# A change to a kernel

A Trainium2 kernel in raw Bass. Each change is traced through the code before it is run; then its result is given, and at the end why.

## The inputs

From the reference program:

~~~python
kernel_name = 'mk_adaln_ffn_d2_seqx_r8_6ee376'
~~~

The reference program's inputs, by name, type and shape:

~~~text
x: float32 [32, 128, 128]
fside_BxS_0: float32 [32, 128]
cond_1024: float32 [32, 128]
L0_cond_coeffs: float32 [3, 3, 3]
L0_ffn_Wg: float32 [128, 8]
L0_ffn_bg: float32 [8]
L0_ffn_W1: float32 [8, 128, 256]
L0_ffn_b1: float32 [8, 256]
L0_ffn_W2: float32 [8, 256, 128]
L0_ffn_b2: float32 [8, 128]
L1_cond_Wx: float32 [128, 128]
L1_cond_Wh: float32 [128, 128]
L1_cond_b: float32 [128]
L1_ffn_ln_scale: float32 [128]
L1_ffn_ln_bias: float32 [128]
L1_ffn_gate_w: float32 [8, 128]
L1_ffn_Wg: float32 [8, 128, 256]
L1_ffn_Wu: float32 [8, 128, 256]
L1_ffn_Wd: float32 [8, 256, 128]
L1_ffn_sWg: float32 [128, 256]
L1_ffn_sWu: float32 [128, 256]
L1_ffn_sWd: float32 [256, 128]
~~~

## The kernel

This version passes the check below. Parts that the changes do not touch are left out, as marked.

~~~python
from contextlib import ExitStack
import concourse.bass as bass
from concourse import mybir
ALU = mybir.AluOpType
ACT = mybir.ActivationFunctionType
F32 = mybir.dt.float32
F32R = mybir.dt.float32r
I32 = mybir.dt.int32
U32 = mybir.dt.uint32
AX_X = mybir.AxisListType.X
P = 128
B, T, D = 32, 128, 128
E, HID, TOPK = 8, 256, 2
NC = HID // P
STEPS = 16
BLK = STEPS * B
TOK = T * B
NB = TOK // BLK
NT = BLK // P
GROUP = 2
NG, GT = NB // GROUP, GROUP * NT
TEMP = 5.0
EPS0, EPS1, LN_EPS = 1e-9, 1e-5, 1e-5
NEG = -3.0e38
ROW_GATE, ROW_LNS, ROW_LNB, ROW_CB, ROW_H0 = 0, 8, 9, 10, 32
SPLIT = 6
ALL_SLOTS, FULL_SLOTS = TOPK * TOK // P + E - 1, 40
assert FULL_SLOTS <= TOPK * SPLIT * BLK // P - (E - 1)
SLOTS = ALL_SLOTS, FULL_SLOTS, ALL_SLOTS - FULL_SLOTS
SHARED_SLOTS = NT
READ = 4
WIDE = tuple(-(-n // READ) * READ for n in SLOTS)
ROWS_AT_COL, PADS_AT_COL = WIDE, tuple(2 * n for n in WIDE)
LAYER_SLOTS = SLOTS[0], SLOTS[1] + SLOTS[2]
REGION = TOK + P
ROW = D + 2
PAD_ROWS = E * REGION
PAD_DEST = 1.0e6
ROWS_RING, OUT_RING = 18, 12
AHEAD, ACT_LAG, DOWN_LAG = 3, (3, 2), (5, 4)
STATE_RING, SILU_RING, ACT_RING = 4, 3, 4
CONSTS = {}
for _name, _size in (("ident", P), ("tri", P), ("ones", P), ("center", P), ("ramp", E), ("region", E), ("ids", GT * TOPK),
                     ("dest", max(LAYER_SLOTS)), ("full", TOK // P), ("upto", E * E), ("slot", max(WIDE)), ("power", NT), ("pad", ROW)):
    CONSTS[_name] = slice(sum(s.stop - s.start for s in CONSTS.values()),
                          sum(s.stop - s.start for s in CONSTS.values()) + _size)
CONST_COLS = CONSTS["pad"].stop
ROWS_AT, COPY_ROWS_AT, RANKS_AT, LAST_RANKS_AT = 0, (1, 2), 1, 15
PAIR_AT, SILU_AT, DOWN_AT = (((2, 3), (4, 5)), ((9, 10), (11, 12))), (4, 11), ((13, 14), (15, 15))
LOGIT1_AT, ROUTER_TANH_AT = (6, 7), 12
TURN_X1_AT, COPY_X1_AT, XP_AT = 8, 10, (13, 14)
FILL = [{s: 2 for s in range(STEPS) if s not in (TURN_X1_AT, *XP_AT)}, {1: 2}] + (NB - 3) * [{}] + [{13: 1, 14: 1}]
GAP_FILL = 14, 12
VAR_STEP = 5
def scatter_step(m):
    return 2 * STEPS + 8 + 9 * m // 5
POST_AT = {"logits": 2, "one": 3, "two": 5, "gates": 8, "rows": 9, "ranks": 11, "blocks": 14, "slots": 16}
RANKS_ROW = POST_AT["ranks"] + AHEAD - SHARED_SLOTS
SCATTER_AT, PADS_AT = range(0, 2 * NT * TOPK), 32
LOADED_TOGETHER = range(2, NB, 2)
def load_of(n):
    return n if n < 2 else n - n % 2
def b_use(n):
    return 2 * n
def step_col(s):
    return (s % 4) * P + (s // 4) * B
def ring_uses(place, size, count):
    return (count - place + size - 1) // size
def earlier(layer, place, size):
    return ring_uses(place, size, LAYER_SLOTS[0]) if layer else 0
class Chain:
    def __init__(self, eng, sem):
        self.eng, self.sem, self.n = eng, sem, 0
    def __call__(self, ins):
        self.n += 1
        ins.then_inc(self.sem, 1)
        self.eng.wait_ge(self.sem, self.n)
def constant_tables():
    import numpy as np
    p, c = np.arange(P)[:, None], np.zeros((P, CONST_COLS), np.float32)
    c[:, CONSTS["ident"]] = np.eye(P)
    c[:, CONSTS["tri"]] = p < np.arange(P)
# ... lines 83 to 85 left out
    c[:, CONSTS["region"]] = REGION * np.arange(E)
    t, k = np.divmod(np.arange(GT * TOPK), TOPK)
    c[:, CONSTS["ids"]] = t // NT * BLK + p * NT + t % NT + k * TOK
    c[:, CONSTS["dest"]] = TOPK * TOK + P * np.arange(max(LAYER_SLOTS)) + p
    c[:, CONSTS["full"]] = P * np.arange(TOK // P)
    c[:, CONSTS["upto"]] = np.tril(np.ones((E, E))).reshape(-1)
# ... lines 92 to 95 left out
def build(nc, consts, x, fside_BxS_0, cond_1024, L0_cond_coeffs, L0_ffn_Wg, L0_ffn_bg, L0_ffn_W1, L0_ffn_b1,
          L0_ffn_W2, L0_ffn_b2, L1_cond_Wx, L1_cond_Wh, L1_cond_b, L1_ffn_ln_scale, L1_ffn_ln_bias,
          L1_ffn_gate_w, L1_ffn_Wg, L1_ffn_Wu, L1_ffn_Wd, L1_ffn_sWg, L1_ffn_sWu, L1_ffn_sWd, out):
    regions = [nc.dram_tensor(f"regions{k}", (PAD_ROWS + P, ROW), F32, kind="Internal").ap() for k in range(2)]
    results = [nc.dram_tensor(f"results{k}", (TOPK * TOK + LAYER_SLOTS[k] * P, D), F32, kind="Internal").ap() for k in range(2)]
    with ExitStack() as ctx:
        def sb(name, shape, dt=F32):
            return ctx.enter_context(nc.sbuf_tensor(name, shape, dt))
        def sem(name):
            return ctx.enter_context(nc.semaphore(name))
        def by_layer(name):
            return [sem(f"{name}{k}") for k in range(2)]
        def by_part(name):
            return [sem(f"{name}{k}") for k in range(3)]
        def carve(buf, *shapes):
            at = 0
            for shape in shapes:
                size = 1
                for s in shape:
                    size *= s
                part, at = buf[:, at:at + size], at + size
                if len(shape) == 2:
                    part = part.rearrange("p (a b) -> p a b", a=shape[0])
                elif len(shape) == 4:
                    part = part.rearrange("p (a b c d) -> p a b c d", a=shape[0], b=shape[1], c=shape[2])
                yield part
        banks = ctx.enter_context(nc.psum_tensor("banks", [P, 8, BLK], F32))
# ... lines 123 to 130 left out
        def rank_ps(layer, n):
            return bank_b if layer == 0 else turned_ps[:, RANKS_ROW % 2, :] if n == NB - 1 else bank_c
# ... lines 133 to 146 left out
        hT, base = sb("hT", [P, (NB + 1) * BLK]), sb("base", [P, NB, BLK])
        parts_buf = sb("parts", [P, NB * TOPK * BLK])
        parts = parts_buf.rearrange("p (n k t) -> p n k t", n=NB, k=TOPK)
        sfac_buf, xT, hrow0 = carve(parts_buf, (3, BLK), (2, BLK), (2, GT, TOPK, ROW))
        sfac = sfac_buf[0:96, :, :]
        stream = sb("stream", [P, 3 * BLK])
        x1T, zt, z = (stream[:, k * BLK:(k + 1) * BLK] for k in range(3))
        hrow1, silu_out, gated, work = carve(first_w, (3, NT, TOPK, ROW), (2, BLK), (2, BLK), (1, 3 * BLK))
        def temporaries(d):
            buf = work[:, 0, :] if d else stream[:, :]
            return carve(buf, (E, TOK // P), (E, E), (WIDE[d], E), (3, WIDE[d]))
        state_hi, state_lo = sb("state_hi", [P, STATE_RING, P], F32R), sb("state_lo", [P, STATE_RING, P], F32R)
        rt = {k: sb("rt_" + k, [P, GT, E]) for k in ("logit", "score", "one1", "d2", "two", "mask", "rank", "pick0", "pick1")}
        rt.update({k: sb("rt_" + k, [P, GT, E + 1]) for k in ("d", "th", "num", "den", "e")})
        rs = {k: sb("rs_" + k, [P, GT]) for k in ("m1", "s1", "s2", "sum", "top", "den", "inv")}
        picks = rt["pick0"], rt["pick1"]
        unused = sb("unused", [P, 1])
        stats, moments = sb("stats", [P, NT, 6]), sb("moments", [P, NT, 2])
        var, rstd = sb("var", [P, NT]), sb("rstd", [P, NT])
        hrows = [hrow0, hrow1]
        tiles_of = GT, NT
        ids = [sb(f"ids{k}", [P, tiles_of[k], TOPK]) for k in range(2)]
        poss = [[sb(f"pos{k}{q}", [P, tiles_of[k], TOPK], U32) for q in range(2 + k)] for k in range(2)]
        pos_f = sb("pos_f", [P, GT, TOPK])
        choices, new_choices = sb("choices", [P, E]), sb("new_choices", [P, E])
        before = [sb(f"before{q}", [P, NT, E]) for q in range(2)]
# ... lines 173 to 181 left out
        (consts_in, params_in, cond_in, w1_in, w2_in, bias_in, wgu_in, wd_in, shared_in, small_in, rnn_w_in,
         parts0_in, y_out) = [
            sem(s) for s in ("consts_in", "params_in", "cond_in", "w1_in", "w2_in", "bias_in", "wgu_in", "wd_in", "shared_in",
                             "small_in", "rnn_w_in", "parts0_in", "y_out")]
        x_in = [sem(f"x_in{n}") for n in range(NB)]
        (cleared, scond_ready, sfac_ready, params_turned, pcol_copied, pcol_ready, gate1_ready, gate1_taken) = [
            sem(s) for s in ("cleared", "scond_ready", "sfac_ready", "params_turned", "pcol_copied", "pcol_ready", "gate1_ready", "gate1_taken")]
        (x_turned, x_copied, poly_ready, poly_taken, z_ready, z_turned, z_copied, logits_ready) = [
            sem(s) for s in ("x_turned", "x_copied", "poly_ready", "poly_taken", "z_ready", "z_turned", "z_copied", "logits_ready")]
        rank_ready, rank_taken = by_layer("rank_ready"), by_layer("rank_taken")
        d_ready, th_ready, chosen_ready, gates_ready, pos_ready = [
            by_layer(s) for s in ("d_ready", "th_ready", "chosen_ready", "gates_ready", "pos_ready")]
        ends_ready, table_ready, pads_done = [by_part(s) for s in ("ends_ready", "table_ready", "pads_done")]
        counted = sem("counted")
        nearly_sent, count_taken = sem("nearly_sent"), sem("count_taken")
        scattered = [[sem(f"scattered{k}{q}") for q in range(2 + k)] for k in range(2)]
        (x1_ready, x1_turned, x1_copied, rnn_ready, h_done, b_ready, b_free, var_ready, rstd_ready) = [
            sem(s) for s in ("x1_ready", "x1_turned", "x1_copied", "rnn_ready", "h_done", "b_ready", "b_free", "var_ready", "rstd_ready")]
        (pair_ready, silu_done, prod_done, down1_done, base_done, wgu_cast, wgu_split, high_ready, slot_silu) = [
            sem(s) for s in ("pair_ready", "silu_done", "prod_done", "down1_done", "base_done", "wgu_cast", "wgu_split", "high_ready", "slot_silu")]
        biased = sem("biased")
        turned, state_ready, up_ready, slot_act, act_turned, act_copied, result_ready, y_ready = [
            by_layer(s) for s in ("turned", "state_ready", "up_ready", "slot_act", "act_turned", "act_copied", "result_ready", "y_ready")]
        one_added, summed = sem("one_added"), sem("summed")
        rows_in = [sem(f"rows_in{s}") for s in range(ROWS_RING)]
        results_out = [sem(f"results_out{s}") for s in range(OUT_RING)]
        parts1_in = [sem(f"parts1_in{n}") for n in range(NB)]
        dve_chain, scatter_go = sem("dve_chain"), sem("scatter_go")
        def hcols(n, off=0, size=BLK):
            return bass.ds((n + 1) * BLK + off, size)
        def counted_after(layer, n):
            return layer and {SPLIT - 1: 1, NB - 1: 2}.get(n)
        def table_values(eng, d, at, count, most):
            return nc.values_load_multi_w_load_instructions(
                tables[d][0:1, bass.ds(at, count)], engines=[eng.engine], min_val=0, max_val=most,
                skip_runtime_bounds_check_because="the vector engine clamped the table's values")[1]
        def shared(w, part, c):
            return w[:, part * HID + c * P:part * HID + (c + 1) * P]
        x_quarters = x.rearrange("b (n q r) d -> q b n (r d)", n=NB, q=4)
        y_quarters = out.rearrange("b (n q r) d -> q b n (r d)", n=NB, q=4)
        result_rows = [r[0:TOPK * TOK, :].rearrange("(k n p r) d -> n p k (r d)", k=TOPK, n=NB, r=NT) for r in results]
        block = ctx.enter_context(nc.Block())
        @block.sync
        def _(sp):
            def load_x(first, blocks):
                for q in range(4):
                    sp.dma_start(base[q * B:(q + 1) * B, first:first + blocks, :], x_quarters[q][:, first:first + blocks, :]).then_inc(
                        x_in[first], 16)
            def finish_regions(d):
                sp.wait_ge(ends_ready[d], 1)
                for row in table_values(sp, d, PADS_AT_COL[d], E, PAD_ROWS - P):
                    sp.dma_start(regions[min(d, 1)][bass.ds(row, P), :], const["pad"]).then_inc(pads_done[d], 16)
            def slot_rows(d, middle=lambda: None):
                layer, start = min(d, 1), SLOTS[1] if d == 2 else 0
                sp.wait_ge(table_ready[d], 1)
                for j in range(SLOTS[d]):
                    if j % READ == 0:
                        first_rows = table_values(sp, d, ROWS_AT_COL[d] + j, READ, PAD_ROWS)
                    if j == 0:
                        blocks_sent = SPLIT if d == 1 else NB
                        for q, sent in enumerate(scattered[layer]):
                            sp.wait_ge(sent, 16 * TOPK * NT * ring_uses(q, 2 + layer, blocks_sent))
                        if d != 1:
                            sp.wait_ge(pads_done[d], 16 * (E + 1))
                    r = start + j
                    if r >= ROWS_RING:
                        sp.wait_ge(y_ready[layer], layer * SHARED_SLOTS + r - ROWS_RING + 1)
                    s = r % ROWS_RING
                    sp.dma_start(rows[layer][:, s, :], regions[layer][bass.ds(first_rows[j % READ], P), :]).then_inc(rows_in[s], 16)
                    if j == PADS_AT:
                        middle()
            def results_landed(layer, count):
                for s in range(OUT_RING):
                    sp.wait_ge(results_out[s], 16 * (earlier(layer, s, OUT_RING) + ring_uses(s, OUT_RING, count)))
            def load_parts(n):
                sp.dma_start(parts[:, n, :, :], result_rows[1][n]).then_inc(parts1_in[n], 16)
            def load_weights():
# ... lines 259 to 307 left out
                    sp.dma_start(y_quarters[q][:, n, :], base[q * B:(q + 1) * B, n, :]).then_inc(y_out, 16)
            sp.wait_ge(y_out, NB * 4 * 16)
        @block.gpsimd
        def _(pool):
            pool.memset(prow[:, :], 0.0).then_inc(cleared, 1)
            def factor(n, c):
                if n:
                    pool.wait_ge(poly_ready, 3 * n - c)
                src = scond[:, c, n * STEPS:(n + 1) * STEPS].rearrange("p (q r) -> p r q", q=4)
                pool.tensor_tensor(
                    sfac[:, c, :].rearrange("p (r q b) -> p r q b", r=4, q=4),
                    src.unsqueeze(3).to_broadcast([96, 4, 4, B]),
                    delta[:, :].unsqueeze(1).unsqueeze(1).to_broadcast([96, 4, 4, B]),
                    ALU.mult).then_inc(sfac_ready, 1)
            def send(layer, n, t, k):
                q = n % (2 + layer)
                pool.indirect_dma_start(regions[layer], bass.IndirectOffsetOnAxis(ap=poss[layer][q][:, t, k:k + 1], axis=0),
                                        hrows[layer][:, q, t, k, :], None).then_inc(scattered[layer][q], 16)
            def scatter0(g):
                pool.wait_ge(z_copied, GROUP * (g + 1))
                pool.wait_ge(pos_ready[0], g + 1)
                pool.sem_inc(scatter_go, 1)
                for t in range(GT):
                    if t == GT - 1 and g == NG - 1:
                        pool.sem_inc(nearly_sent, 1)
                    for k in range(TOPK):
                        send(0, g, t, k)
            def scatter1(m):
                n, i = divmod(m, NT * TOPK)
                if i == 0:
                    pool.wait_ge(b_free, b_use(n) + 1)
                    pool.wait_ge(pos_ready[1], n + 1)
                    pool.sem_inc(scatter_go, 1)
                if n < SPLIT:
                    pool.wait_ge(h_done, scatter_step(m) + 1)
                send(1, n, *divmod(i, TOPK))
            def inv_std(n):
                pool.wait_ge(var_ready, n + 1)
                pool.tensor_tensor(rstd[:, :], var[:, :], const["power"], ALU.pow).then_inc(rstd_ready, 1)
            def add_one(n):
                pool.wait_ge(parts0_in, 16 * (n + 1))
                pool.tensor_tensor(parts[:, n, 0, :], base[:, n, :], parts[:, n, 0, :], ALU.add).then_inc(one_added, 1)
            def send_result(layer, r):
                s = r % OUT_RING
                pool.wait_ge(y_ready[layer], layer * SHARED_SLOTS + r + 1)
                pool.indirect_dma_start(results[layer], bass.IndirectOffsetOnAxis(ap=y_dest[:, s:s + 1], axis=0),
                                        y_row[:, s, :], None).then_inc(results_out[s], 16)
            pool.wait_ge(scond_ready, 1)
            for n in range(GROUP):
                for c in (2, 1, 0):
# ... lines 358 to 362 left out
            for first in (0, 1, *LOADED_TOGETHER):
                pool.wait_ge(x_in[first], 4 * 16)
            for n in range(1, 4):
                add_one(n)
            m = 0
            for i in range(1, NB):
                inv_std(i - 1)
                if i + 3 < NB:
                    add_one(i + 3)
                while m < SPLIT * NT * TOPK and scatter_step(m) < STEPS * (i + 1) + VAR_STEP:
                    scatter1(m)
                    m += 1
            inv_std(NB - 1)
            for r in range(LAYER_SLOTS[1]):
                if r in SCATTER_AT:
                    scatter1(SPLIT * NT * TOPK + SCATTER_AT.index(r))
                send_result(1, r)
        @block.scalar
        def _(act):
            for a in range(3):
                act.dma_start(ypow[a * B:(a + 1) * B, 0, :], cond_1024).then_inc(cond_in, 16)
            for a in range(3):
                act.dma_start(coef[a * B:(a + 1) * B, :],
                              L0_cond_coeffs[a].rearrange("b c -> (b c)").unsqueeze(0).to_broadcast([B, 9])).then_inc(cond_in, 16)
            for a in range(1, 3):
                act.dma_start(xpow[a * B:(a + 1) * B, :], fside_BxS_0).then_inc(cond_in, 16)
            def load_tables(function):
                nc.scalar.activation(unused[:, :], pcol[:, 0:1], function)
            def copy_x(n):
                act.wait_ge(x_turned, n + 1)
                if n >= 2:
                    act.wait_ge(z_ready, n - 1)
                nc.scalar.copy(xT[:, n % 2, :], turn_x_ps).then_inc(x_copied, 1)
            def copy_z(n):
                g, half = divmod(n, GROUP)
                act.wait_ge(z_turned, n + 1)
                if g >= 2 and half == 0:
                    act.wait_ge(scattered[0][g % 2], 16 * GT * TOPK * (g // 2))
                src = bank_c.rearrange("p (t d) -> p t d", t=NT)
                for k in range(TOPK):
                    ins = nc.scalar.copy(hrow0[:, g % 2, half * NT:(half + 1) * NT, k, 0:D], src)
                ins.then_inc(z_copied, 1)
            def router_tanh(layer, n):
                act.wait_ge(d_ready[layer], n + 1)
                part = slice(0, tiles_of[layer])
                nc.scalar.activation(rt["th"][:, part, :], rt["d"][:, part, :], ACT.Tanh,
                                     scale=0.5 / (TEMP if layer == 0 else 1.0)).then_inc(th_ready[layer], 1)
            def cast_wgu(e):
                cols_e = slice(e * 2 * HID, (e + 1) * 2 * HID)
                nc.scalar.copy(wgu_hi[:, cols_e], wgu[:, cols_e]).then_inc(wgu_cast, 1)
            def copy_turned0(j):
                act.wait_ge(turned[0], j + 1)
                if j >= STATE_RING:
                    act.wait_ge(up_ready[0], j - STATE_RING + 1)
                nc.scalar.copy(state0[:, j % STATE_RING, :], turned_ps[:, j % 2, 0:P]).then_inc(state_ready[0], 1)
            def gelu(j):
                act.wait_ge(biased, j + 1)
                if j >= ACT_RING:
                    act.wait_ge(act_turned[0], j - ACT_RING + 1)
                nc.scalar.activation(act_row[:, j % ACT_RING, :], silu_row[:, j % SILU_RING, :], ACT.Gelu).then_inc(slot_act[0], 1)
            def copy_act(layer, j):
                act.wait_ge(act_turned[layer], j + 1)
                if j >= ACT_RING:
                    act.wait_ge(result_ready[layer], j - ACT_RING + 1)
                nc.scalar.copy(act_col[:, j % ACT_RING, :], act_turned_ps[:, j % 2, 0:HID]).then_inc(act_copied[layer], 1)
            def slots0():
                lag, count = ACT_LAG[0], SLOTS[0]
                for j in range(AHEAD):
                    copy_turned0(j)
                for j in range(count + lag - 1):
                    if j + AHEAD < count:
                        copy_turned0(j + AHEAD)
                    if j >= lag:
                        copy_act(0, j - lag)
                    if j < count:
                        gelu(j)
                copy_act(0, count - 1)
            def tanh_step(n, p, s):
                act.wait_ge(rnn_ready, STEPS * n + s + 1)
                nc.scalar.activation(hT[:, hcols(n, step_col(s), B)], rnn_ps[:, p, step_col(s):step_col(s) + B],
                                     ACT.Tanh, bias=pcol[:, ROW_CB:ROW_CB + 1]).then_inc(h_done, 1)
            def copy_x1(n):
                act.wait_ge(x1_turned, n + 1)
                nc.scalar.copy(x1T, bank_c).then_inc(x1_copied, 1)
            def copy_rows(n, p, k):
                if k == 0:
                    act.wait_ge(b_ready, b_use(n) + 1)
                    if n >= 3:
                        act.wait_ge(scattered[1][n % 3], 16 * NT * TOPK * (n // 3))
                ins = nc.scalar.copy(hrow1[:, n % 3, :, k, 0:D], bank_b.rearrange("p (t d) -> p t d", t=NT))
                if k == TOPK - 1:
                    ins.then_inc(b_free, 1)
            def silu(n, c):
                w = NC * n + c
                act.wait_ge(pair_ready, 2 * w + 1)
                if n:
                    act.wait_ge(prod_done, w - 1)
                nc.scalar.activation(silu_out[:, c, :], pair_ps[:, 0, :], ACT.Silu).then_inc(silu_done, 1)
            def stream_body(i, p):
                post, ahead = i > 0, i + 1 < NB
                for s in range(STEPS):
                    tanh_step(i, p, s)
                    if post:
                        if s in COPY_ROWS_AT:
# ... lines 467 to 473 left out
            def round_turned(r):
                act.wait_ge(turned[1], r + 1)
                if r == 0:
                    act.wait_ge(wgu_split, E)
                if r >= STATE_RING:
                    act.wait_ge(up_ready[1], SHARED_SLOTS + r - STATE_RING + 1)
                nc.scalar.copy(state_hi[:, r % STATE_RING, :], turned_ps[:, r % 2, 0:P]).then_inc(high_ready, 1)
            def slot_silu_of(q):
                act.wait_ge(up_ready[1], q + 1)
                if q >= SILU_RING:
                    act.wait_ge(slot_act[1], q - SILU_RING + 1)
                nc.scalar.activation(silu_row[:, q % SILU_RING, :], up_ps[:, q % 2, 0:HID], ACT.Silu).then_inc(slot_silu, 1)
            def slots1():
                last, lag, count = NB - 1, ACT_LAG[1], SHARED_SLOTS + LAYER_SLOTS[1]
                for k in range(TOPK):
                    copy_rows(last, last % 2, k)
                for q in range(count):
# ... lines 491 to 498 left out
                for q in range(count - lag, count):
                    copy_act(1, q)
            act.wait_ge(params_turned, 1)
            nc.scalar.copy(pcol[:, :], param_ps[:, 0:P]).then_inc(pcol_copied, 1)
            copy_x(0)
# ... lines 504 to 506 left out
            for g in range(NG):
# ... lines 508 to 515 left out
                if g == 1:
                    act.wait_ge(wgu_in, 32)
                if g >= NG // 2:
                    for e in range(E // 2 * (g - NG // 2), E // 2 * (g - NG // 2 + 1)):
# ... lines 520 to 527 left out
            for n in range(NB):
                act.wait_ge(summed, n + 1)
                for q in (0, 1):
                    act.dma_start(y_quarters[q][:, n, :], base[q * B:(q + 1) * B, n, :]).then_inc(y_out, 16)
        @block.vector
        def _(dve):
            link = Chain(dve, dve_chain)
            def per_tile(v, n):
                return v[:, 0:n].unsqueeze(2).to_broadcast([P, n, E])
            def per_expert(v, n):
                return v[:, :].unsqueeze(1).to_broadcast([P, n, E])
            def factor(n, c):
                dve.wait_ge(poly_ready, 3 * n - c)
                src = scond[:, c, n * STEPS:(n + 1) * STEPS].rearrange("p (q r) -> p r q", q=4)
                dve.tensor_tensor(
                    sfac[:, c, :].rearrange("p (r q b) -> p r q b", r=4, q=4),
                    src.unsqueeze(3).to_broadcast([96, 4, 4, B]),
                    delta[:, :].unsqueeze(1).unsqueeze(1).to_broadcast([96, 4, 4, B]),
                    ALU.mult).then_inc(sfac_ready, 1)
            def factors(n):
                for c in (2, 1, 0):
                    factor(n, c)
# ... lines 550 to 565 left out
            def logits0(g):
                dve.wait_ge(logits_ready, GROUP * (g + 1))
                link(dve.tensor_tensor(rt["logit"][:, :, :], logit_ps[:, 0:GT * E].rearrange("p (t e) -> p t e", e=E),
                                       per_expert(gate_b0, GT), ALU.add))
            def variance1(n, p):
                dve.wait_ge(b_free, b_use(n) + 1)
                for t in range(NT):
                    ins = dve.bn_stats(stats[:, t, :], hrow1[:, n % 3, t, 0, 0:D])
                link(ins)
                for t in range(NT):
                    ins = dve.bn_aggr(moments[:, t, :], stats[:, t, :])
                link(ins)
                dve.tensor_scalar(var[:, :], moments[:, :, 1:2].squeeze(2), LN_EPS, None, ALU.add).then_inc(var_ready, 1)
            def logits1(n):
                use = b_use(n) + 1
                dve.wait_ge(b_ready, use + 1)
                dve.wait_ge(rstd_ready, n + 1)
                logit = rt["logit"][:, 0:NT, :]
                dve.tensor_tensor(logit, bank_b[:, 0:NT * E].rearrange("p (t e) -> p t e", e=E),
                                  per_tile(rstd, NT), ALU.mult).then_inc(b_free, 1)
                dve.wait_ge(b_free, use + 1)
                link(dve.tensor_tensor(logit, logit, per_expert(gate_b1, NT), ALU.add))
            def choose_one(layer, n):
                tiles = tiles_of[layer]
                logit, score, one1, d2 = (rt[k][:, 0:tiles, :] for k in ("logit", "score", "one1", "d2"))
                d, m2 = rt["d"][:, 0:tiles, 0:E], rt["d"][:, 0:tiles, E:E + 1].squeeze(2)
                link(dve.tensor_reduce(rs["m1"][:, 0:tiles], logit, AX_X, ALU.max))
                link(dve.tensor_tensor(d, logit, per_tile(rs["m1"], tiles), ALU.subtract))
                link(dve.scalar_tensor_tensor(out=score, in0=d, scalar=0.0, in1=per_expert(const["ramp"], tiles), op0=ALU.is_ge, op1=ALU.mult))
                link(dve.tensor_reduce(rs["s1"][:, 0:tiles], score, AX_X, ALU.max))
                link(dve.tensor_tensor(one1, score, per_tile(rs["s1"], tiles), ALU.is_equal))
                link(dve.scalar_tensor_tensor(out=d2, in0=one1, scalar=NEG, in1=d, op0=ALU.mult, op1=ALU.add))
                dve.tensor_reduce(m2, d2, AX_X, ALU.max).then_inc(d_ready[layer], 1)
                dve.wait_ge(d_ready[layer], n + 1)
            def choose_two(layer, n):
                tiles = tiles_of[layer]
                score, one1, d2, two = (rt[k][:, 0:tiles, :] for k in ("score", "one1", "d2", "two"))
                link(dve.tensor_tensor(score, d2, rt["d"][:, 0:tiles, E:E + 1].to_broadcast([P, tiles, E]), ALU.is_equal))
# ... lines 604 to 616 left out
            def choose(layer, n):
                choose_one(layer, n)
                choose_two(layer, n)
            def gate_values(layer, n):
                tiles = tiles_of[layer]
                th, num, den, e = (rt[k][:, 0:tiles, :] for k in ("th", "num", "den", "e"))
                e2 = rt["e"][:, 0:tiles, E:E + 1].squeeze(2)
                dve.wait_ge(th_ready[layer], n + 1)
                link(dve.tensor_scalar(den, th, -1.0, 1.0, ALU.mult, ALU.add))
                dve.reciprocal(den, den)
                link(dve.tensor_scalar(num, th, 1.0, None, ALU.add))
                link(dve.tensor_tensor(e, num, den, ALU.mult))
                dve.tensor_scalar(rs["top"][:, 0:tiles], e2, 1.0, None, ALU.add)
                link(dve.tensor_reduce(rs["sum"][:, 0:tiles], rt["e"][:, 0:tiles, 0:E], AX_X, ALU.add))
                link(dve.scalar_tensor_tensor(out=rs["den"][:, 0:tiles], in0=rs["sum"][:, 0:tiles], scalar=(EPS0, EPS1)[layer],
                                              in1=rs["top"][:, 0:tiles], op0=ALU.mult, op1=ALU.add))
                link(dve.reciprocal(rs["inv"][:, 0:tiles], rs["den"][:, 0:tiles]))
            def gate_rows(layer, n, q):
                tiles = tiles_of[layer]
                e2, hrow = rt["e"][:, 0:tiles, E:E + 1].squeeze(2), hrows[layer][:, q, :, :, :]
                ring = 2 + layer
                if n >= ring:
                    dve.wait_ge(scattered[layer][q], 16 * tiles * TOPK * (n // ring))
                dve.tensor_copy(hrow[:, :, 0, D:D + 1].squeeze(2), rs["inv"][:, 0:tiles])
                dve.tensor_tensor(hrow[:, :, 1, D:D + 1].squeeze(2), e2, rs["inv"][:, 0:tiles], ALU.mult)
                link(dve.tensor_copy(hrow[:, :, :, D + 1:D + 2].squeeze(3), ids[layer][:, :, :]))
                dve.tensor_scalar(ids[layer][:, :, :], ids[layer][:, :, :], float(tiles * P), None, ALU.add).then_inc(gates_ready[layer], 1)
                dve.wait_ge(gates_ready[layer], n + 1)
            def gates(layer, n, q):
                gate_values(layer, n)
                gate_rows(layer, n, q)
            def positions(layer, n, q):
                tiles = tiles_of[layer]
                rank = rt["rank"][:, 0:tiles, :]
                dve.wait_ge(rank_ready[layer], n + 1)
                dve.tensor_tensor(rank, rank_ps(layer, n)[:, 0:tiles * E].rearrange("p (t e) -> p t e", e=E),
                                  per_expert(const["region"], tiles), ALU.add).then_inc(rank_taken[layer], 1)
                d = counted_after(layer, n)
                if d:
                    dve.tensor_scalar(counts[:, :], count_ps[d], 1.0 - P if d == 1 else 0.0, None, ALU.add).then_inc(count_taken, 1)
                    dve.wait_ge(count_taken, d)
                if layer == 0:
# ... lines 659 to 663 left out
                if layer == 0 and n < NG - 1:
                    dve.tensor_tensor(choices[:, :], choices[:, :], new_choices[:, :], ALU.add)
                for k in range(TOPK):
                    ins = dve.tensor_reduce(pos_f[:, 0:tiles, k:k + 1].squeeze(2), picks[k][:, 0:tiles, :], AX_X, ALU.add)
                link(ins)
                dve.tensor_copy(poss[layer][q][:, :, :], pos_f[:, 0:tiles, :]).then_inc(pos_ready[layer], 1)
            def find_ends(d):
                if d == 0:
                    dve.wait_ge(counted, 1)
                    link(dve.tensor_copy(counts[:, :], count_ps[0]))
                link(dve.tensor_tensor(ends[:, :], counts[:, :], const["region"], ALU.add))
                dve.tensor_copy(tables[d][:, PADS_AT_COL[d]:], ends[:, :]).then_inc(ends_ready[d], 1)
                dve.wait_ge(ends_ready[d], 1)
            def find_blocks(d):
# ... lines 678 to 687 left out
                if d == 1:
                    link(dve.tensor_scalar(over[:, :], ends[:, :], -float(FULL_SLOTS), 0.0, ALU.add, ALU.max))
                    link(dve.tensor_tensor(used[:, 0:E], blocks[:, :], over[:, :], ALU.subtract))
                    link(dve.tensor_scalar(used[:, 0:E], used[:, 0:E], 0.0, None, ALU.max))
                if d == 2:
                    link(dve.tensor_tensor(blocks[:, :], blocks[:, :], used[:, 0:E], ALU.add))
                    link(dve.tensor_tensor(blocks[:, :], blocks[:, :], used[:, 1:E + 1], ALU.subtract))
            def make_table(d):
# ... lines 696 to 705 left out
                if d == 2:
                    link(dve.tensor_scalar(starts, starts, used[:, 0:1], None, ALU.add))
                link(dve.tensor_scalar(slot_row, slot_e, float(REGION), None, ALU.mult))
                link(dve.scalar_tensor_tensor(out=slot_row, in0=starts, scalar=float(P), in1=slot_row, op0=ALU.mult, op1=ALU.add))
                link(dve.tensor_scalar(slot_row, slot_row, float(PAD_ROWS), None, ALU.min))
# ... lines 711 to 713 left out
            def add_bias(j, e):
                dve.wait_ge(up_ready[0], j + 1)
                if j >= SILU_RING:
                    dve.wait_ge(slot_act[0], j - SILU_RING + 1)
                dve.tensor_tensor(silu_row[:, j % SILU_RING, :], up_ps[:, j % 2, 0:HID], b1[:, bass.ds(e * HID, HID)], ALU.add).then_inc(biased, 1)
            def gate_result(layer, r, e=None):
                s, q = r % OUT_RING, layer * SHARED_SLOTS + r
                dve.wait_ge(result_ready[layer], q + 1)
                if r >= OUT_RING:
                    dve.wait_ge(results_out[s], 16 * (earlier(layer, s, OUT_RING) + r // OUT_RING))
                row, y = rows[layer][:, r % ROWS_RING, :], y_row[:, s, :]
                gate, result = row[:, D:D + 1], result_ps[:, q % 2, 0:D]
                if layer == 0:
                    link(dve.tensor_tensor(y, result, b2[:, bass.ds(e * D, D)], ALU.add))
                    result = y
                dve.tensor_tensor(y_dest[:, s:s + 1], row[:, D + 1:D + 2], const["dest"][:, r:r + 1], ALU.min)
                dve.tensor_scalar(y, result, gate, None, ALU.mult).then_inc(y_ready[layer], 1)
            def slots0():
                lag = DOWN_LAG[0]
                experts = []
                for j in range(SLOTS[0]):
                    if j % READ == 0:
                        experts = [*experts[-lag:], *table_values(dve, 0, j, READ, E - 1)]
                    k = j % READ + min(j - j % READ, lag)
                    add_bias(j, experts[k])
                    if j >= lag:
                        gate_result(0, j - lag, experts[k - lag])
                for j in range(SLOTS[0] - lag, SLOTS[0]):
                    gate_result(0, j, experts[k - (SLOTS[0] - 1 - j)])
            def sum_x1(n):
                if n == 0:
                    dve.wait_ge(x_in[0], 4 * 16)
                    dve.wait_ge(parts0_in, 16)
                    link(dve.tensor_tensor(parts[:, 0, 0, :], base[:, 0, :], parts[:, 0, 0, :], ALU.add))
                else:
                    dve.wait_ge(one_added, n)
                dve.tensor_tensor(base[:, n, :], parts[:, n, 0, :], parts[:, n, 1, :], ALU.add).then_inc(x1_ready, 1)
            def multiply(n, c):
                w = NC * n + c
                dve.wait_ge(silu_done, w + 1)
                dve.wait_ge(pair_ready, 2 * w + 2)
                if n:
                    dve.wait_ge(down1_done, w - 1)
                dve.tensor_tensor(gated[:, c, :], silu_out[:, c, :], pair_ps[:, 1, :], ALU.mult).then_inc(prod_done, 1)
            def add_shared(n, p):
                dve.wait_ge(down1_done, NC * (n + 1))
                dve.wait_ge(x1_ready, n + 1)
                block_rows = base[:, bass.ds(n, 1), :].squeeze(1)
                dve.tensor_tensor(block_rows, acc[:, p, :], block_rows, ALU.add).then_inc(base_done, 1)
# ... lines 763 to 783 left out
            def split_turned(r):
                dve.wait_ge(high_ready, r + 1)
                if r >= STATE_RING:
                    dve.wait_ge(up_ready[1], SHARED_SLOTS + r - STATE_RING + 1)
                dve.tensor_tensor(state_lo[:, r % STATE_RING, :], turned_ps[:, r % 2, 0:P], state_hi[:, r % STATE_RING, :].bitcast(F32),
                                  ALU.subtract).then_inc(state_ready[1], 1)
            def multiply_slot(q):
                dve.wait_ge(slot_silu, q + 1)
                if q >= ACT_RING:
                    dve.wait_ge(act_turned[1], q - ACT_RING + 1)
                dve.tensor_tensor(act_row[:, q % ACT_RING, :], silu_row[:, q % SILU_RING, :], up_ps[:, q % 2, HID:2 * HID],
                                  ALU.mult).then_inc(slot_act[1], 1)
            def add_shared_slot(q):
                dve.wait_ge(result_ready[1], q + 1)
                tile = base[:, NB - 1, q * P:(q + 1) * P]
                dve.tensor_tensor(tile, result_ps[:, q % 2, 0:D], tile, ALU.add).then_inc(y_ready[1], 1)
            def finish(q):
                if q < SHARED_SLOTS:
                    add_shared_slot(q)
                else:
                    gate_result(1, q - SHARED_SLOTS)
# ... lines 805 to 834 left out
            def add_parts(n):
                dve.wait_ge(parts1_in[n], 16)
                link(dve.tensor_tensor(base[:, n, :], base[:, n, :], parts[:, n, 0, :], ALU.add))
                dve.tensor_tensor(base[:, n, :], base[:, n, :], parts[:, n, 1, :], ALU.add).then_inc(summed, 1)
# ... lines 839 to 859 left out
            dve.tensor_scalar(wgate1[:, :], pcol[:, ROW_GATE:ROW_GATE + E], pcol[:, ROW_LNS:ROW_LNS + 1], None, ALU.mult)
            dve.tensor_scalar(lnb_tile[:, :], const["ones"], pcol[:, ROW_LNB:ROW_LNB + 1], None, ALU.mult).then_inc(pcol_ready, 1)
            for n in range(GROUP):
                condition(n)
# ... lines 864 to 896 left out
        def _(pe):
            def mm(dst, w, v, start=True, stop=True, **kw):
                return nc.tensor.matmul(dst, w, v, start=start, stop=stop, **kw)
            def turn(bank, tiles, ready):
                for t, tile in enumerate(tiles):
                    ins = nc.tensor.transpose(bank[:, t * P:(t + 1) * P], tile, ident)
                ins.then_inc(ready, 1)
            def turn_x(n):
                pe.wait_ge(x_in[load_of(n)], 4 * 16)
                if n:
                    pe.wait_ge(x_copied, n)
                turn(turn_x_ps, [base[:, n, t * P:(t + 1) * P] for t in range(NT)], x_turned)
            def polynomial(n):
                for c in (2, 1, 0):
                    pe.wait_ge(sfac_ready, 3 * n + 3 - c)
                    k = 3 * n + 2 - c
                    if k >= len(poly_ps):
                        last, power = divmod(k - len(poly_ps), 3)
                        pe.wait_ge(*((z_ready, last + 1) if power == 2 else (poly_taken, 2 * last + power + 1)))
                    mm(poly_ps[k % len(poly_ps)], xpow[:, :], sfac[:, c, :]).then_inc(poly_ready, 1)
            def rows_and_logits(n):
                pe.wait_ge(z_ready, n + 1)
                if n:
                    pe.wait_ge(z_copied, n)
                turn(bank_c, [z[:, t * P:(t + 1) * P] for t in range(NT)], z_turned)
                if n and n % GROUP == 0:
                    pe.wait_ge(d_ready[0], n // GROUP)
                for t in range(NT):
                    at = (n % GROUP * NT + t) * E
                    ins = mm(logit_ps[:, at:at + E], z[:, t * P:(t + 1) * P], wgate0[:, :])
                ins.then_inc(logits_ready, 1)
            def ranks0(g):
                dst = bank_b[:, 0:GT * E]
                mask = rt["mask"][:, :, :].rearrange("p t e -> p (t e)")
                pe.wait_ge(chosen_ready[0], g + 1)
                if g:
                    pe.wait_ge(rank_taken[0], g)
                mm(dst, const["tri"], mask, stop=False, skip_group_check=True)
                mm(dst.rearrange("p (t e) -> p t e", e=E), const["ones"], choices[:, :].unsqueeze(1).to_broadcast([P, GT, E]),
                   start=False, stop=False, skip_group_check=True)
                for t in range(1, GT):
                    ins = mm(dst[:, t * E:], const["ones"], mask[:, 0:(GT - t) * E], start=False, stop=(t == GT - 1), skip_group_check=True)
                ins.then_inc(rank_ready[0], 1)
# ... lines 940 to 952 left out
            def count0():
                for t in range(GT):
                    mm(count_ps[0], const["ones"], rt["mask"][:, t, :], start=(t == 0), stop=False, skip_group_check=True)
                mm(count_ps[0], const["ones"], choices[:, :], start=False, skip_group_check=True).then_inc(counted, 1)
            def turn_rows(layer, r):
                s = r % ROWS_RING
                pe.wait_ge(rows_in[s], 16 * (earlier(layer, s, ROWS_RING) + r // ROWS_RING + 1))
                if r >= 2:
                    pe.wait_ge(state_ready[layer], r - 1)
                elif layer:
                    pe.wait_ge(rank_taken[1], NB - 1)
                if layer and r == RANKS_ROW:
                    pe.wait_ge(rank_taken[1], NB)
                    pe.wait_ge(count_taken, 2)
                nc.tensor.transpose(turned_ps[:, r % 2, 0:P], rows[layer][:, s, 0:D], ident).then_inc(turned[layer], 1)
            def hidden_slot(j, e):
                pe.wait_ge(state_ready[0], j + 1)
                if j >= 2:
                    pe.wait_ge(biased, j - 1)
                mm(up_ps[:, j % 2, 0:HID], state0[:, j % STATE_RING, :], w1[:, bass.ds(e * HID, HID)]).then_inc(up_ready[0], 1)
            def gate_and_up(q, e):
                pe.wait_ge(slot_act[1], q - 1)
                r = q - SHARED_SLOTS
                s = r % STATE_RING
                pe.wait_ge(state_ready[1], r + 1)
                expert = bass.ds(e * 2 * HID, 2 * HID)
                mm(up_ps[:, q % 2, :], state_hi[:, s, :], wgu_hi[:, expert], stop=False)
                mm(up_ps[:, q % 2, :], state_hi[:, s, :], wgu_lo[:, expert], start=False, stop=False)
                mm(up_ps[:, q % 2, :], state_lo[:, s, :], wgu_hi[:, expert], start=False).then_inc(up_ready[1], 1)
            def shared_gate_and_up(q):
                if q >= 2:
                    pe.wait_ge(slot_act[1], q - 1)
                else:
                    pe.wait_ge(prod_done, NC * (NB - 1))
                mm(up_ps[:, q % 2, :], hT[:, hcols(NB - 1, q * P, P)], sw_raw[:, 0:2 * HID]).then_inc(up_ready[1], 1)
            def turn_act(layer, j):
                pe.wait_ge(slot_act[layer], j + 1)
                if j >= 2:
                    pe.wait_ge(act_copied[layer], j - 1)
                elif layer and j == 1:
                    pe.wait_ge(b_free, b_use(NB))
                turn(act_turned_ps[:, j % 2, :], [act_row[:, j % ACT_RING, c * P:(c + 1) * P] for c in range(NC)], act_turned[layer])
            def slot_down(layer, j, w, at):
                pe.wait_ge(act_copied[layer], j + 1)
                if j >= 2:
                    pe.wait_ge(y_ready[layer], j - 1)
                elif layer:
                    pe.wait_ge(base_done, NB - 1)
                for c in range(NC):
                    ins = mm(result_ps[:, j % 2, 0:D], act_col[:, j % ACT_RING, c * P:(c + 1) * P],
                             w[:, bass.ds(at + c * P, P)], start=(c == 0), stop=(c == NC - 1))
                ins.then_inc(result_ready[layer], 1)
# ... lines 1005 to 1050 left out
            def turn_back(n):
                pe.wait_ge(x1_ready, n + 1)
                if n:
                    pe.wait_ge(x1_copied, n)
                if n >= 3:
                    pe.wait_ge(rank_taken[1], n - 2)
                turn(bank_c, [base[:, n, t * P:(t + 1) * P] for t in range(NT)], x1_turned)
            def rnn_input(n, p, k):
                if k == 0:
                    pe.wait_ge(x1_copied, n + 1)
                    if n >= 2:
                        pe.wait_ge(h_done, STEPS * (n - 1) + 1)
                cols = slice(k * BLK // 2, (k + 1) * BLK // 2)
                mm(rnn_ps[:, p, cols], wx[:, :], x1T[:, cols], start=(k == 0), stop=False, skip_group_check=True)
            def rnn_step(n, p, s):
                pe.wait_ge(h_done, STEPS * n + s + 1)
                prev = hT[:, hcols(n, step_col(s - 1), B)] if s else hT[:, hcols(n - 1, step_col(STEPS - 1), B)]
                mm(rnn_ps[:, p, step_col(s):step_col(s) + B], wh[:, :], prev, start=False, stop=True,
                   skip_group_check=True).then_inc(rnn_ready, 1)
            def state_rows(n):
                pe.wait_ge(h_done, STEPS * (n + 1) + 1)
                if n:
                    pe.wait_ge(b_free, b_use(n))
                turn(bank_b, [hT[:, hcols(n, t * P, P)] for t in range(NT)], b_ready)
            def logits1(n, tiles):
                if tiles[0] == 0:
                    pe.wait_ge(b_free, b_use(n) + 1)
                for t in tiles:
                    ins = mm(bank_b[:, t * E:(t + 1) * E], hT[:, hcols(n, t * P, P)], wgate1c[:, :])
                if tiles[-1] == NT - 1:
                    ins.then_inc(b_ready, 1)
            def pair(n, c, part, k):
                w = NC * n + c
                if k == 0 and w:
                    pe.wait_ge((silu_done, prod_done)[part], w)
                off = k * BLK // 2
                ins = mm(pair_ps[:, part, off:off + BLK // 2], shared(sw_raw, part, c), hT[:, hcols(n, off, BLK // 2)])
                if k:
                    ins.then_inc(pair_ready, 1)
            def down1(n, p, c, tiles):
                w = NC * n + c
                if c == 0 and tiles[0] == 0 and n >= 2:
                    pe.wait_ge(base_done, n - 1)
                pe.wait_ge(prod_done, w + 1)
                for t in tiles:
                    tile = slice(t * P, (t + 1) * P)
                    ins = mm(acc[:, p, tile], gated[:, c, tile], shared(sw_raw, 2, c), start=(c == 0 and t == 0),
                             stop=(c == NC - 1), skip_group_check=True)
                if tiles[-1] == NT - 1:
                    ins.then_inc(down1_done, 1)
            def keep_warm(units=0):
                if units > 0:
                    pe.wait_ge(silu_done, units)
                mm(pair_ps[:, 0, :], wgu_hi[:, 0:P], wgu_hi[:, 0:2 * HID])
# ... lines 1105 to 1172 left out
            for s in range(OUT_RING):
                pe.wait_ge(results_out[s], 16 * ring_uses(s, OUT_RING, SLOTS[0]))
            for _ in range(GAP_FILL[1]):
                keep_warm()
# ... lines 1177 to 1184 left out
INPUTS = ("x", "fside_BxS_0", "cond_1024", "L0_cond_coeffs", "L0_ffn_Wg", "L0_ffn_bg", "L0_ffn_W1", "L0_ffn_b1",
          "L0_ffn_W2", "L0_ffn_b2", "L1_cond_Wx", "L1_cond_Wh", "L1_cond_b", "L1_ffn_ln_scale", "L1_ffn_ln_bias",
          "L1_ffn_gate_w", "L1_ffn_Wg", "L1_ffn_Wu", "L1_ffn_Wd", "L1_ffn_sWg", "L1_ffn_sWu", "L1_ffn_sWd")
def kernel(**inputs):
# ... lines 1189 to 1193 left out
    for name, a in [("consts", constant_tables())] + [(n, np.ascontiguousarray(inputs[n])) for n in INPUTS]:
        arrays[f"in_{name}"] = a
        args.append(nc.dram_tensor(f"in_{name}", a.shape, mybir.dt.from_np(a.dtype), kind="ExternalInput").ap())
    out = nc.dram_tensor("out", (B, T, D), F32, kind="ExternalOutput").ap()
# ... lines 1198 to 1201 left out
~~~

## The check

Each version is built for the chip and then run in the instruction-level simulator with its race detector on. The run must end, and the outputs must be finite and agree with the reference within bounds. A version can fail by a data race, a semaphore race, a deadlock, NaN or inf, wrong values, a read of memory that it has not written, or a refusal by the build. The simulator fills memory that was never written with NaN and refuses most reads of bytes that still belong to an earlier tile.

## Change 1, to the kernel above

~~~diff
--- before.py
+++ after.py
@@ -194,7 +194,7 @@
         ends_ready, table_ready, pads_done = [by_part(s) for s in ("ends_ready", "table_ready", "pads_done")]
         counted = sem("counted")
         nearly_sent, count_taken = sem("nearly_sent"), sem("count_taken")
-        scattered = [[sem(f"scattered{k}{q}") for q in range(2 + k)] for k in range(2)]
+        scattered = [[[sem(f"scattered{k}{q}{pick}") for pick in range(TOPK)] for q in range(2 + k)] for k in range(2)]
         (x1_ready, x1_turned, x1_copied, rnn_ready, h_done, b_ready, b_free, var_ready, rstd_ready) = [
             sem(s) for s in ("x1_ready", "x1_turned", "x1_copied", "rnn_ready", "h_done", "b_ready", "b_free", "var_ready", "rstd_ready")]
         (pair_ready, silu_done, prod_done, down1_done, base_done, wgu_cast, wgu_split, high_ready, slot_silu) = [
@@ -240,7 +240,8 @@
                     if j == 0:
                         blocks_sent = SPLIT if d == 1 else NB
                         for q, sent in enumerate(scattered[layer]):
-                            sp.wait_ge(sent, 16 * TOPK * NT * ring_uses(q, 2 + layer, blocks_sent))
+                            for pick in range(TOPK):
+                                sp.wait_ge(sent[pick], 16 * NT * ring_uses(q, 2 + layer, blocks_sent))
                         if d != 1:
                             sp.wait_ge(pads_done[d], 16 * (E + 1))
                     r = start + j
@@ -320,9 +321,12 @@
                     delta[:, :].unsqueeze(1).unsqueeze(1).to_broadcast([96, 4, 4, B]),
                     ALU.mult).then_inc(sfac_ready, 1)
             def send(layer, n, t, k):
-                q = n % (2 + layer)
+                ring = 2 + layer
+                q, sent = n % ring, tiles_of[layer] * (n // ring) + t
+                if t:
+                    pool.wait_ge(scattered[layer][q][k], 16 * sent)
                 pool.indirect_dma_start(regions[layer], bass.IndirectOffsetOnAxis(ap=poss[layer][q][:, t, k:k + 1], axis=0),
-                                        hrows[layer][:, q, t, k, :], None).then_inc(scattered[layer][q], 16)
+                                        hrows[layer][:, q, t, k, :], None).then_inc(scattered[layer][q][k], 16)
             def scatter0(g):
                 pool.wait_ge(z_copied, GROUP * (g + 1))
                 pool.wait_ge(pos_ready[0], g + 1)
@@ -397,7 +401,8 @@
                 g, half = divmod(n, GROUP)
                 act.wait_ge(z_turned, n + 1)
                 if g >= 2 and half == 0:
-                    act.wait_ge(scattered[0][g % 2], 16 * GT * TOPK * (g // 2))
+                    for pick in range(TOPK):
+                        act.wait_ge(scattered[0][g % 2][pick], 16 * GT * (g // 2))
                 src = bank_c.rearrange("p (t d) -> p t d", t=NT)
                 for k in range(TOPK):
                     ins = nc.scalar.copy(hrow0[:, g % 2, half * NT:(half + 1) * NT, k, 0:D], src)
@@ -448,7 +453,8 @@
                 if k == 0:
                     act.wait_ge(b_ready, b_use(n) + 1)
                     if n >= 3:
-                        act.wait_ge(scattered[1][n % 3], 16 * NT * TOPK * (n // 3))
+                        for pick in range(TOPK):
+                            act.wait_ge(scattered[1][n % 3][pick], 16 * NT * (n // 3))
                 ins = nc.scalar.copy(hrow1[:, n % 3, :, k, 0:D], bank_b.rearrange("p (t d) -> p t d", t=NT))
                 if k == TOPK - 1:
                     ins.then_inc(b_free, 1)
@@ -636,7 +642,8 @@
                 e2, hrow = rt["e"][:, 0:tiles, E:E + 1].squeeze(2), hrows[layer][:, q, :, :, :]
                 ring = 2 + layer
                 if n >= ring:
-                    dve.wait_ge(scattered[layer][q], 16 * tiles * TOPK * (n // ring))
+                    for pick in range(TOPK):
+                        dve.wait_ge(scattered[layer][q][pick], 16 * tiles * (n // ring))
                 dve.tensor_copy(hrow[:, :, 0, D:D + 1].squeeze(2), rs["inv"][:, 0:tiles])
                 dve.tensor_tensor(hrow[:, :, 1, D:D + 1].squeeze(2), e2, rs["inv"][:, 0:tiles], ALU.mult)
                 link(dve.tensor_copy(hrow[:, :, :, D + 1:D + 2].squeeze(3), ids[layer][:, :, :]))
~~~

### Trace

1. The diff, hunk by hunk.
- Declarations: `scattered[k][q]` becomes `scattered[k][q][pick]`, so 2+3 semaphores become 4+6.
- SP `slot_rows`: one wait per ring place becomes two, each at `16 * NT * ring_uses(...)`.
- Pool `send`: the increment goes to the pick's own semaphore. For `t > 0` a new wait asks for `16 * sent`, where `sent = tiles_of[layer] * (n // ring) + t`.
- ACT `copy_z`: the wait before reuse of `hrow0` is split by pick.
- ACT `copy_rows`: the wait before reuse of `hrow1` is split by pick.
- DVE `gate_rows`: the wait before the gate and id columns are rewritten is split by pick.
No buffer, bank, shape or address changes.

2. Constants: `BLK` = 512, `NT` = 4, `GT` = 8, `NB` = 8, `NG` = 4, `TOPK` = 2, `SPLIT` = 6. Layer 0 has ring 2 and 8 tiles per group; layer 1 has ring 3 and 4 tiles per block.

3. Declarations. Do the extra five semaphores fit? Adding the printed lists: 13 + 8 + 8 + 8 + 4 + 10 + 9 + 1 + 2 = 63 before `scattered`. After it come 9 + 9 + 1 + 16 + 2 + 18 + 12 + 8 + 2 = 77. With 10 for `scattered` that makes 150, and unseen lines or the block may add some. The Trainium skill's overview gives 256 per NeuronCore, of which some are reserved, so the extra five likely fit. The names run `scattered000` to `scattered121`, all different. In the nested comprehension `k` and `q` are bound outside `pick`, so `range(2 + k)` is still right.

4. `send`, names. `tiles_of = GT, NT` is set in `build` before the blocks run, and `ring`, `q` and `sent` are local. The argument `k` is the pick: `scatter0` passes `t, k`, and `scatter1` passes `divmod(i, TOPK)`, giving (0,0), (0,1), (1,0), … (3,1). No name is unbound.

5. `send`, layer 0 counts. Group 0 (q = 0): at t = 0 nothing is waited for. At t = 1 the wait is 16, and one DMA of pick k has been issued on `[0][0][k]`, giving 16. At t = 7 the wait is 112, with seven issued. The group ends at 128. Group 2 (q = 0, n//ring = 1): t = 1 waits for 16 * 9 = 144, with 8 + 1 issued; t = 7 waits for 240; the end is 256. Groups 1 and 3 do the same on q = 1. Every target equals the increments of already issued DMAs.

6. `send`, layer 1 counts. Block 0: waits 16, 32, 48 at t = 1, 2, 3, ending at 64. Block 3 (n//3 = 1): t = 1 waits for 16 * 5 = 80, ending at 128. Block 6 (n//3 = 2): t = 1 waits for 16 * 9 = 144, ending at 192. Block 7 (q = 1): t = 3 waits for 16 * 11 = 176, with 8 + 3 issued. The counts are attainable and exact.

7. Can Pool wait for something that needs Pool? The DMA awaited in `send(t)` was issued by `send(t-1)`, earlier in the same stream. The Trainium skill's DMA page says DMA engines do not wait on semaphores once work is queued, so the increment needs no further instruction. The only effect on `inv_std`, `add_one` and `send_result` behind it is delay. In the last loop, r = 0..15 runs `scatter1(48)` to `scatter1(63)` with the old `b_free` and `pos_ready` waits in the same order. No new edge runs from another engine to Pool, so no cycle arises.

8. Can different increments meet one of the new waits? The Trainium skill warns that two DMAs in flight on one semaphore may fill each other's count. For one pick, t = 2 is issued only after t = 1's DMA has landed, so inside a group at most one DMA per semaphore is in flight. The open place is t = 0, which has no wait. Could group 2's t = 0 be issued while group 0's t = 7 is still flying?

9. `scatter0(2)` first waits `pos_ready[0] >= 3`. `positions` for group 2 needs `rank_ready`, and its last `tensor_copy` feeds `pos_ready`. Where the printed order of `gate_rows` against `positions` is not visible, a second path exists: `pool.wait_ge(z_copied, GROUP * (g + 1))` asks for 6, and `copy_z(4)` increments its fifth only after ACT waits `scattered[0][0][pick]` at 16 * 8 * 1 = 128 for both picks. So group 0 has landed before group 2's t = 0 on every schedule.

10. Layer 1, the same question: `scatter1` at i = 0 waits `b_free >= 2n + 1`. For n = 3 that increment comes from `copy_rows(3)` with k = 1, and its k = 0 half waited `[1][0][pick] >= 64` for both picks. Block 0 is therefore complete. Block 6 behaves the same with 128. The in-flight bound of one per semaphore holds across groups too; the shared semaphore used to carry up to 16.

11. Readers. `copy_z`: g = 2 asks for 128 and g = 3 asks for 128 on q = 1; each pick's group posts 8 * 16 = 128. `gate_rows`, layer 0: 16 * 8 * (n//2) gives the same 128. `gate_rows`, layer 1: 16 * 4 * (n//3), so 64 for n = 3..5 and 128 for n = 6, 7. `copy_rows` uses the same numbers. All cover both picks, so overwriting `hrow0` or `hrow1` still follows every read by the DMAs.

12. `slot_rows`. d = 0: 16 * 4 * `ring_uses(q, 2, 8)` = 16 * 4 * 4 = 256; each q serves two groups of 8 DMAs per pick, also 256. d = 1: `ring_uses(q, 3, 6)` = 2 gives 128, blocks q and q + 3. Could block 6 contribute to q = 0's 128 early? Step 10 puts block 6 after blocks 0 and 3 landed. d = 2: counts 3, 3, 2 give 192, 192, 128, matching blocks {0,3,6}, {1,4,7}, {2,5}. Row reads stay ordered after their scatters.

13. Position tables: rewriting `poss[layer][q]` is covered by the same reuse waits; part of `positions` is left out, but its wait was not altered and more ordering was added. Any old-form use of `scattered` in unprinted lines cannot be judged here.

14. `nearly_sent` and `scatter_go` still fire from Pool at the same program points, only later. The added `wait_ge` sits just before an indirect DMA on the same engine, a legal form already used in `send_result`.

15. No fault is found. The riskiest access is the new Pool wait at t = 1 of a reused ring place, 144 in both layers. It is closed by `z_copied` and `b_free`, which carry ACT's waits on both picks. The forecast is that the version is slower on Pool and passes.

Verdict before the run: it passes the check (chance of passing: 91 in 100).

### Result

The version passed the check. It also gave the right result on a Trainium2 chip.

## Why change 1 passed

A near version failed with a semaphore race:

~~~text
SemaphoreRace: Pool (I-1471) waits for semaphore $163 scattered00 >= 16, which can be met by Pool (I-1465) (incremented it to 16) and also by Pool (I-1468) (incremented it to 32): on hardware the wait may pass after either.
~~~

From that version to this one (the hunks that bear on the fault; 4 others are left out):

~~~diff
--- before.py
+++ after.py
@@ -30,5 +30,4 @@
 SHARED_SLOTS = NT
 READ = 4
-IN_FLIGHT = 2
 WIDE = tuple(-(-n // READ) * READ for n in SLOTS)
 ROWS_AT_COL, PADS_AT_COL = WIDE, tuple(2 * n for n in WIDE)
@@ -196,5 +195,5 @@
         counted = sem("counted")
         nearly_sent, count_taken = sem("nearly_sent"), sem("count_taken")
-        scattered = [[sem(f"scattered{k}{q}") for q in range(2 + k)] for k in range(2)]
+        scattered = [[[sem(f"scattered{k}{q}{pick}") for pick in range(TOPK)] for q in range(2 + k)] for k in range(2)]
         (x1_ready, x1_turned, x1_copied, rnn_ready, h_done, b_ready, b_free, var_ready, rstd_ready) = [
             sem(s) for s in ("x1_ready", "x1_turned", "x1_copied", "rnn_ready", "h_done", "b_ready", "b_free", "var_ready", "rstd_ready")]
@@ -322,10 +322,10 @@
                     ALU.mult).then_inc(sfac_ready, 1)
             def send(layer, n, t, k):
-                q = n % (2 + layer)
-                i = t * TOPK + k
-                if i >= IN_FLIGHT:
-                    pool.wait_ge(scattered[layer][q], 16 * (tiles_of[layer] * TOPK * (n // (2 + layer)) + i - IN_FLIGHT + 1))
+                ring = 2 + layer
+                q, sent = n % ring, tiles_of[layer] * (n // ring) + t
+                if t:
+                    pool.wait_ge(scattered[layer][q][k], 16 * sent)
                 pool.indirect_dma_start(regions[layer], bass.IndirectOffsetOnAxis(ap=poss[layer][q][:, t, k:k + 1], axis=0),
-                                        hrows[layer][:, q, t, k, :], None).then_inc(scattered[layer][q], 16)
+                                        hrows[layer][:, q, t, k, :], None).then_inc(scattered[layer][q][k], 16)
             def scatter0(g):
                 pool.wait_ge(z_copied, GROUP * (g + 1))
~~~

The likeliest break is the new Pool wait in `send`, since a count on a DMA semaphore is unambiguous only while no later DMA on it can supply the increments. In this version `pool.wait_ge(scattered[layer][q][k], 16 * sent)` follows every earlier increment on that pick's semaphore. At t = 1 in group 0 it asks for 16 with one DMA issued there, and at t = 7 for 112 with seven.

At t = 0 there is no wait, so reused places depend on other lines. For group 2, `z_copied` must reach 6, and `copy_z(4)` first waits for 128 on both picks. For layer 1 block 3, `b_free` must reach 7, and `copy_rows(3)` first waits for 64 on both.

The near version had one semaphore per place and `IN_FLIGHT = 2`. At i = 2 it waited for 16 * (0 + 2 - 2 + 1) = 16 while the DMAs for i = 0 and i = 1 could both be in flight. The message says `scattered00 >= 16` "can be met by" I-1465 and "also by" I-1468; the values 16 and 32 make these the first two sends on that semaphore, i = 0 and i = 1. The `pick` index gives them separate semaphores. The rule is in the message, and the Trainium skill's DMA page agrees: one semaphore per in-flight slot.

The trace in hindsight. The forecast was right. Step 8 decided it by limiting each semaphore to one DMA in flight inside a group, and steps 9 and 10 carried that limit across groups and blocks. The recount agrees: 63 + 77 + 10 = 150 printed semaphores; waits of 144 and 240 in group 2; 80 in block 3 and 176 in block 7; SP totals of 256, 128, and 192, 192, 128. One figure in step 15 is too broad: 144 at t = 1 holds in layer 1 only for blocks 6 and 7, while blocks 3 to 5, the first reuse, wait for 80, as step 6 has it for block 3; the conclusion is not affected. Step 13 rested on the partly left-out `positions`; the pass shows no race there in the simulator, and the chip run gave the right result. Step 15's slower Pool was not run as a timing.

To carry over. When waits are added to throttle DMAs, check for every target that no later DMA on the same semaphore can already be in flight unless its increment is ordered after those the target counts, including at the first unguarded issue of a reused ring place.
